# Folding the context LayerNorm scale into the value weights: work split between TensorE, VectorE and ScalarE, with the constants and semaphores that go with it

A Trainium2 kernel in raw Bass, reviewed for correctness before it was run.

## The reference

~~~python
import numpy as np
import jax
import jax.numpy as jnp
def _softmax(x, axis=-1):
    return jax.nn.softmax(x, axis=axis)
def _gelu(x):
    return jax.nn.gelu(x, approximate=True)
def _silu(x):
    return jax.nn.silu(x)
def _sigmoid(x):
    return jax.nn.sigmoid(x)
def _layernorm(x, axis=-1, eps=1e-05):
    m = jnp.mean(x, axis=axis, keepdims=True)
    v = jnp.var(x, axis=axis, keepdims=True)
    return (x - m) / jnp.sqrt(v + eps)
def _scatter_add(tgt, idx, src, axis=0):
    return tgt.at[idx].add(src)
def _segment_sum(src, seg, n):
    return jax.ops.segment_sum(src, seg, n)
kernel_name = 'mk_perceiver_d1_seqx_r4_df94c9'
def setup_inputs(seed: int=0):
    np.random.seed(seed)
    _w = jnp.asarray
    def _rec_inputs():
        import jax
        import jax.numpy as jnp
        _rk = jax.random.key(seed)
        x = -0.000929 + 1 * jax.random.normal(jax.random.fold_in(_rk, 1), (1, 128, 256), jnp.float32)
        _lenS = 128 - jax.random.randint(jax.random.fold_in(_rk, 7), (1,), 0, max(1, 128 // 4) + 1, jnp.int32)
        _lenS2 = 12544 - jax.random.randint(jax.random.fold_in(_rk, 8), (1,), 0, max(1, 12544 // 4) + 1, jnp.int32)
        _ctx_1024P = jax.random.normal(jax.random.fold_in(_rk, 11), (1, 16, 256), jnp.float32)
        _ctx_1024c = jax.random.dirichlet(jax.random.fold_in(_rk, 511), 0.3 * jnp.ones((16,), jnp.float32), (1, 12544))
        _ctx_1024t = jnp.einsum('bsk,bkd->bsd', _ctx_1024c, _ctx_1024P)
        _ctx_1024t = _ctx_1024t * jax.lax.rsqrt(jnp.mean(jnp.square(_ctx_1024t)) + 1e-12) * 0.953939
        ctx_1024 = -1.52775e-05 + 0.999936 * (_ctx_1024t + 0.3 * jax.random.normal(jax.random.fold_in(_rk, 611), (1, 12544, 256), jnp.float32))
        return (x, ctx_1024)
    x, ctx_1024 = _rec_inputs()
    def _L0_xattn_setup():
        import jax, jax.numpy as jnp
        import numpy as np
        DIM = 256
        H = 16
        D = 64
        INNER = H * D
        EPS = 1e-05
        def layernorm(x, w, b):
            mu = jnp.mean(x, axis=-1, keepdims=True)
            var = jnp.var(x, axis=-1, keepdims=True)
            return (x - mu) * jax.lax.rsqrt(var + EPS) * w + b
        key = jax.random.key(seed)
        ks = jax.random.split(key, 8)
        B, N, S = (4, 64, 2048)
        s = 1.0 / np.sqrt(DIM)
        return {'latents': jax.random.normal(ks[0], (B, N, DIM), jnp.float32), 'context': jax.random.normal(ks[1], (B, S, DIM), jnp.float32), 'ln_l_w': jnp.ones((DIM,), jnp.float32), 'ln_l_b': jnp.zeros((DIM,), jnp.float32), 'ln_c_w': jnp.ones((DIM,), jnp.float32), 'ln_c_b': jnp.zeros((DIM,), jnp.float32), 'Wq': jax.random.normal(ks[2], (DIM, INNER), jnp.float32) * s, 'Wkv': jax.random.normal(ks[3], (DIM, 2 * INNER), jnp.float32) * s, 'Wo': jax.random.normal(ks[4], (INNER, DIM), jnp.float32) * (1.0 / np.sqrt(INNER)), 'bo': jnp.zeros((DIM,), jnp.float32)}
    _L0_xattn_all = _L0_xattn_setup()
    _L0_xattn_in = {k: v for k, v in _L0_xattn_all.items() if k in ('ln_l_w', 'ln_l_b', 'ln_c_w', 'ln_c_b', 'Wq', 'Wkv', 'Wo', 'bo')}
    del _L0_xattn_all
    def _L0_attn_setup():
        import jax, jax.numpy as jnp
        import numpy as np
        EMBED = 256
        HEADS = 16
        HEAD_DIM = EMBED // HEADS
        RANK = 8
        ALPHA = 16
        SCALE_LORA = ALPHA / RANK
        def _lora_linear(x, W, b, A, B):
            return x @ W.T + b + SCALE_LORA * (x @ A.T @ B.T)
        key = jax.random.key(seed)
        ks = jax.random.split(key, 17)
        d = {'x': jax.random.normal(ks[0], (2, 512, EMBED), dtype=jnp.float32)}
        names = ['q', 'k', 'v', 'o']
        i = 1
        for n in names:
            d[f'W{n}'] = jax.random.normal(ks[i], (EMBED, EMBED), dtype=jnp.float32) * 0.02
            i += 1
            d[f'b{n}'] = jnp.zeros((EMBED,), dtype=jnp.float32)
            d[f'A{n}'] = jax.random.normal(ks[i], (RANK, EMBED), dtype=jnp.float32) * 0.02
            i += 1
            d[f'B{n}'] = jax.random.normal(ks[i], (EMBED, RANK), dtype=jnp.float32) * 0.02
            i += 1
        return d
    _L0_attn_all = _L0_attn_setup()
    _L0_attn_in = {k: v for k, v in _L0_attn_all.items() if k in ('Wq', 'bq', 'Aq', 'Bq', 'Wk', 'bk', 'Ak', 'Bk', 'Wv', 'bv', 'Av', 'Bv', 'Wo', 'bo', 'Ao', 'Bo')}
    del _L0_attn_all
    def _L0_ffn_setup():
        import jax, jax.numpy as jnp
        import numpy as np
        FP8_MAX = 448.0
        FP8 = jnp.float8_e4m3fn
        key = jax.random.key(seed)
        kx, kw, kb = jax.random.split(key, 3)
        B, S, D_in, D_out = (4, 2048, 256, 256)
        x = jax.random.normal(kx, (B, S, D_in), dtype=jnp.float32)
        w = jax.random.normal(kw, (D_out, D_in), dtype=jnp.float32) * 0.02
        weight_scale = jnp.maximum(jnp.max(jnp.abs(w)), 1e-12) / FP8_MAX
        weight = (w / weight_scale).astype(FP8)
        bias = jax.random.normal(kb, (D_out,), dtype=jnp.float32) * 0.01
        return {'x': x, 'weight': weight, 'weight_scale': weight_scale, 'bias': bias}
    _L0_ffn_all = _L0_ffn_setup()
    _L0_ffn_in = {k: v for k, v in _L0_ffn_all.items() if k in ('weight', 'weight_scale', 'bias')}
    del _L0_ffn_all
    return {'x': x, 'ctx_1024': ctx_1024, 'L0_xattn_ln_l_w': _L0_xattn_in['ln_l_w'], 'L0_xattn_ln_l_b': _L0_xattn_in['ln_l_b'], 'L0_xattn_ln_c_w': _L0_xattn_in['ln_c_w'], 'L0_xattn_ln_c_b': _L0_xattn_in['ln_c_b'], 'L0_xattn_Wq': _L0_xattn_in['Wq'], 'L0_xattn_Wkv': _L0_xattn_in['Wkv'], 'L0_xattn_Wo': _L0_xattn_in['Wo'], 'L0_xattn_bo': _L0_xattn_in['bo'], 'L0_attn_Wq': _L0_attn_in['Wq'], 'L0_attn_bq': _L0_attn_in['bq'], 'L0_attn_Aq': _L0_attn_in['Aq'], 'L0_attn_Bq': _L0_attn_in['Bq'], 'L0_attn_Wk': _L0_attn_in['Wk'], 'L0_attn_bk': _L0_attn_in['bk'], 'L0_attn_Ak': _L0_attn_in['Ak'], 'L0_attn_Bk': _L0_attn_in['Bk'], 'L0_attn_Wv': _L0_attn_in['Wv'], 'L0_attn_bv': _L0_attn_in['bv'], 'L0_attn_Av': _L0_attn_in['Av'], 'L0_attn_Bv': _L0_attn_in['Bv'], 'L0_attn_Wo': _L0_attn_in['Wo'], 'L0_attn_bo': _L0_attn_in['bo'], 'L0_attn_Ao': _L0_attn_in['Ao'], 'L0_attn_Bo': _L0_attn_in['Bo'], 'L0_ffn_weight': _L0_ffn_in['weight'], 'L0_ffn_weight_scale': _L0_ffn_in['weight_scale'], 'L0_ffn_bias': _L0_ffn_in['bias']}
def reference(x, ctx_1024, L0_xattn_ln_l_w, L0_xattn_ln_l_b, L0_xattn_ln_c_w, L0_xattn_ln_c_b, L0_xattn_Wq, L0_xattn_Wkv, L0_xattn_Wo, L0_xattn_bo, L0_attn_Wq, L0_attn_bq, L0_attn_Aq, L0_attn_Bq, L0_attn_Wk, L0_attn_bk, L0_attn_Ak, L0_attn_Bk, L0_attn_Wv, L0_attn_bv, L0_attn_Av, L0_attn_Bv, L0_attn_Wo, L0_attn_bo, L0_attn_Ao, L0_attn_Bo, L0_ffn_weight, L0_ffn_weight_scale, L0_ffn_bias):
    import jax
    import jax.numpy as jnp
    def _L0_xattn_ref(latents, context, ln_l_w, ln_l_b, ln_c_w, ln_c_b, Wq, Wkv, Wo, bo):
        import jax, jax.numpy as jnp
        import numpy as np
        DIM = 256
        H = 16
        D = 64
        INNER = H * D
        EPS = 1e-05
        def layernorm(x, w, b):
            mu = jnp.mean(x, axis=-1, keepdims=True)
            var = jnp.var(x, axis=-1, keepdims=True)
            return (x - mu) * jax.lax.rsqrt(var + EPS) * w + b
        b, n, _ = latents.shape
        s = context.shape[1]
        lat = layernorm(latents, ln_l_w, ln_l_b)
        ctx = layernorm(context, ln_c_w, ln_c_b)
        q = (lat @ Wq).reshape(b, n, H, D).transpose(0, 2, 1, 3)
        kv = ctx @ Wkv
        k, v = jnp.split(kv, 2, axis=-1)
        k = k.reshape(b, s, H, D).transpose(0, 2, 1, 3)
        v = v.reshape(b, s, H, D).transpose(0, 2, 1, 3)
        scale = D ** (-0.5)
        attn = jnp.einsum('bhnd,bhsd->bhns', q, k) * scale
        attn = jnp.clip(attn, -11.0, 11.0)
        attn = jax.nn.softmax(attn, axis=-1)
        out = jnp.einsum('bhns,bhsd->bhnd', attn, v)
        out = out.transpose(0, 2, 1, 3).reshape(b, n, INNER)
        return out @ Wo + bo
    def _L0_attn_ref(x, Wq, bq, Aq, Bq, Wk, bk, Ak, Bk, Wv, bv, Av, Bv, Wo, bo, Ao, Bo):
        import jax, jax.numpy as jnp
        import numpy as np
        EMBED = 256
        HEADS = 16
        HEAD_DIM = EMBED // HEADS
        RANK = 8
        ALPHA = 16
        SCALE_LORA = ALPHA / RANK
        def _lora_linear(x, W, b, A, B):
            return x @ W.T + b + SCALE_LORA * (x @ A.T @ B.T)
        N, S, _ = x.shape
        Q = _lora_linear(x, Wq, bq, Aq, Bq).reshape(N, S, HEADS, HEAD_DIM)
        K = _lora_linear(x, Wk, bk, Ak, Bk).reshape(N, S, HEADS, HEAD_DIM)
        V = _lora_linear(x, Wv, bv, Av, Bv).reshape(N, S, HEADS, HEAD_DIM)
        energy = jnp.einsum('nqhd,nkhd->nhqk', Q, K) / jnp.sqrt(jnp.float32(HEAD_DIM))
        attn = jax.nn.softmax(energy, axis=-1)
        out = jnp.einsum('nhqk,nkhd->nqhd', attn, V).reshape(N, S, EMBED)
        return _lora_linear(out, Wo, bo, Ao, Bo)
    def _L0_ffn_ref(x, weight, weight_scale, bias):
        import jax, jax.numpy as jnp
        import numpy as np
        FP8_MAX = 448.0
        FP8 = jnp.float8_e4m3fn
        amax = jnp.max(jnp.abs(x), axis=-1, keepdims=True)
        x_scale = jnp.maximum(amax, 1e-12) / FP8_MAX
        qinput = (x / x_scale).astype(FP8)
        A = qinput.astype(x.dtype) * x_scale
        Bm = weight.astype(x.dtype) * weight_scale
        out = jnp.einsum('bsk,nk->bsn', A, Bm) + bias
        return out.astype(x.dtype)
    x = x + _L0_xattn_ref(_layernorm(x, axis=-1), ctx_1024, L0_xattn_ln_l_w, L0_xattn_ln_l_b, L0_xattn_ln_c_w, L0_xattn_ln_c_b, L0_xattn_Wq, L0_xattn_Wkv, L0_xattn_Wo, L0_xattn_bo)
    x = x + _L0_attn_ref(_layernorm(x, axis=-1), L0_attn_Wq, L0_attn_bq, L0_attn_Aq, L0_attn_Bq, L0_attn_Wk, L0_attn_bk, L0_attn_Ak, L0_attn_Bk, L0_attn_Wv, L0_attn_bv, L0_attn_Av, L0_attn_Bv, L0_attn_Wo, L0_attn_bo, L0_attn_Ao, L0_attn_Bo)
    x = x + _L0_ffn_ref(_layernorm(x, axis=-1), L0_ffn_weight, L0_ffn_weight_scale, L0_ffn_bias)
    return x
_drawn_inputs = setup_inputs
def setup_inputs(seed=0):
    import zlib
    import numpy as np
    out = dict(_drawn_inputs(seed))
    spreads = {'L0_xattn_ln_l_w': (1.0, 0.2),
     'L0_xattn_ln_l_b': (0.0, 0.481),
     'L0_xattn_ln_c_w': (1.0, 0.2),
     'L0_xattn_ln_c_b': (0.0, 0.1),
     'L0_xattn_bo': (0.0, 0.1),
     'L0_attn_bq': (0.0, 0.8),
     'L0_attn_bk': (0.0, 2.0),
     'L0_attn_bv': (0.0, 0.291),
     'L0_attn_bo': (0.0, 0.41)}
    factors = {'L0_attn_Wq': 8.0,
     'L0_attn_Aq': 8.0,
     'L0_attn_Bq': 8.0,
     'L0_attn_Wk': 8.0,
     'L0_attn_Ak': 8.0,
     'L0_attn_Bk': 8.0,
     'L0_attn_Av': 8.0,
     'L0_attn_Bv': 7.918,
     'L0_attn_Ao': 8.0,
     'L0_attn_Bo': 8.0,
     'L0_ffn_bias': 27.822}
    for name, (base, spread) in spreads.items():
        noise = np.random.default_rng([zlib.crc32(name.encode()), seed]).standard_normal(out[name].shape)
        drawn = base * np.exp(spread * noise) if base else spread * noise
        out[name] = jnp.asarray(drawn.astype(out[name].dtype))
    for name, factor in factors.items():
        out[name] = (out[name] * factor).astype(out[name].dtype)
    return out
~~~

## The kernel before

This version passed the check below.

Parts that the change does not touch are left out, as marked.

~~~python
from contextlib import ExitStack
import numpy as np
import concourse.bass as bass
from concourse import mybir
ALU = mybir.AluOpType
ACT = mybir.ActivationFunctionType
AX_X = mybir.AxisListType.X
F32 = mybir.dt.float32
F32R = mybir.dt.float32r
BF16 = mybir.dt.bfloat16
U8 = mybir.dt.uint8
U16 = mybir.dt.uint16
I32 = mybir.dt.int32
FP16 = mybir.dt.float16
P = 128
EPS = 1e-5
FP8_MAX = 448.0
LORA_SCALE = 2.0
def perceiver_layer(
    nc, x, ctx, ln_l_w, ln_l_b, ln_c_w, ln_c_b, Wq, Wkv, Wo, bo,
    aWq, abq, aAq, aBq, aWk, abk, aAk, aBk, aWv, abv, aAv, aBv, aWo, abo, aAo, aBo,
    f_weight, f_scale, f_bias, out,
):
    _, N, D = x.shape
    S = ctx.shape[1]
    INNER = Wq.shape[1]
    H = 16
    DH = INNER // H
    KD = D // P
    MI = INNER // P
    TILES = S // P
    PAIRS = TILES // 2
    PASSES = 2
    HP = H // PASSES
    CH = 2
    CW = HP * P // CH
    HC = HP // CH
    ALL = PASSES * TILES
    SCALE = DH ** -0.5
    EXP_LO, EXP_HI = (float(np.float32(np.exp(np.float64(s)))) for s in (-11.0, 11.0))
    AH = 16
    AD = D // AH
    R = aAq.shape[0]
    HT = P // AD
    VW = DH + 1
    HB = 512 // VW
    assert N == P and S == TILES * P and TILES == 2 * PAIRS and D == 2 * P
    with ExitStack() as stack:
        def sb(name, shape, dt=F32):
            return stack.enter_context(nc.sbuf_tensor(name, shape, dt))
        def sem(name):
            return stack.enter_context(nc.semaphore(name))
        bank = [stack.enter_context(nc.psum_tensor(f"bank{n}", [P, 512], F32)) for n in range(8)]
        acc = [[bank[k * CH + c] for c in range(CH)] for k in range(KD)]
        sc_bank = bank[4:6]
        tr_bank = bank[6:8]
        ident = sb("ident", [P, P])
        identb = sb("identb", [P, P], BF16)
        ones = sb("ones", [P, D])
# ... lines 60 to 65 left out
        lat_w, lat_b = sb("lat_w", [P, KD]), sb("lat_b", [P, KD])
        ctx_w, ctx_b = sb("ctx_w", [P, KD]), sb("ctx_b", [P, KD])
        xn = sb("xn", [P, D])
        lat = sb("lat", [P, D])
# ... lines 70 to 90 left out
        sums = sb("sums", [P, KD, H * P])
        foldT = sb("foldT", [P, KD, D])
        neg_w_last = sb("neg_w_last", [P, 1])
        av = sb("av", [P, AH, AD + 1])
# ... lines 95 to 122 left out
        PROLOGUE_TILE = end[0] // D
# ... lines 124 to 127 left out
        a_pT = qTbd.rearrange("p m a q -> p (m a) q")
        wv = from_start(KD * INNER).rearrange("p (k n) -> p k n", k=KD)
        wo = from_start(MI * D).rearrange("p (m n) -> p m n", m=MI)
        bo_row = from_start(D, 1)
# ... lines 132 to 137 left out
        LATE_TILE = -(-used[0] // D)
        wvE = from_start(KD * H * VW).rearrange("p (k h v) -> p k h v", k=KD, h=H)
        awE = [from_start(KD * D).rearrange("p (k n) -> p k n", k=KD) for n in range(4)]
        x1, hn, x2, x2b, fn, fv, f_pow, f_magic, f_sum, y = (
# ... lines 142 to 152 left out
        s_late = sem("late_weights_loaded")
        s_const = sem("pool_constants_ready")
        s_dstep = sem("dve_step_done")
        s_pstep = sem("pool_step_done")
        s_var = sem("variance_ready")
        s_rstd = sem("rstd_ready")
        s_latn = sem("lat_normalised")
        s_latTp = sem("lat_transposed")
        s_latT = sem("latT_ready")
        s_wkTp = sem("wk_transposed")
        s_wkT = sem("wkT_ready")
        s_qTp = sem("qT_computed")
        s_qTtop = sem("qT_upper_heads_ready")
        s_qTbot = sem("qT_lower_heads_ready")
        s_qkp = sem("qk_computed")
        s_qkhi = sem("qk_hi_ready")
        s_qklo = sem("qk_lo_ready")
        s_tile = [sem(f"ctx_tile{b}_loaded") for b in range(2)]
        s_cvar = sem("ctx_variance_ready")
        s_crstd = sem("ctx_rstd_ready")
        s_z = sem("z_ready")
        s_zsplit = sem("z_split_ready")
        s_tr = sem("z_transposed")
        s_cT = sem("cT_stored")
        s_cTsplit = sem("cT_split_ready")
        s_scores = sem("scores_ready")
        s_exp = sem("exp_ready")
        s_psplit = sem("probs_split_ready")
        s_pv = sem("pv_done")
        s_save = [sem(f"sums_saved{c}") for c in range(CH)]
        s_foldT = sem("foldT_ready")
        s_wvp = sem("wvE_computed")
        s_wvE = sem("wvE_ready")
        s_wvden = sem("wvE_denominator_column_ready")
        s_zhi = sem("z_hi_ready")
        s_cst = sem("ctx_stats_ready")
        s_cag = sem("ctx_mean_var_ready")
        s_cth = sem("cT_hi_ready")
        s_phi = sem("probs_hi_ready")
        s_clip = sem("probs_clipped")
        s_heads = sem("head_outputs_computed")
        s_lora = sem("loraA_scaled")
        s_awp = [sem(f"attn_weights_{n}_computed") for n in "qkvo"]
        s_awE = [sem(f"attn_weights_{n}_ready") for n in "qkvo"]
        s_recip = sem("denominators_inverted")
        s_att = sem("head_outputs_normalised")
        s_attTp = sem("head_outputs_transposed")
        s_attT0 = sem("attT_heads_0_7_ready")
        s_attT1 = sem("attT_heads_8_15_ready")
        s_xattn = sem("cross_attention_computed")
        s_hn = sem("h_normalised")
        s_hTp = sem("h_transposed")
        s_hT = sem("hT_ready")
        s_akp = sem("self_k_computed")
        s_aqp = sem("self_q_computed")
        s_ak1 = sem("self_kT_heads_8_15_with_bias")
        s_avp = sem("self_v_computed")
        s_aqT = sem("self_qT_ready")
        s_akT = [sem(f"self_kT_half{m}_ready") for m in range(KD)]
# ... lines 212 to 233 left out
        LATE = 16 * (3 + 4 * 3 + 4 + 3)
        COLS = 16 * 4
# ... lines 236 to 246 left out
        AW_BANK = (4, 5, 3, 3)
        UNROLL = 4
        LOOPED = (PAIRS - 1 - 2) // UNROLL * UNROLL
# ... lines 250 to 258 left out
        def _(sp):
# ... lines 260 to 271 left out
            bias_all = bass.AP(f_bias.tensor, 0, [[0, P], [1, D]])
            late_loads = [(wv, wkv[:, :, INNER:2 * INNER]), (wo, rows(Wo)), (bo_row, row(bo))]
            for n, (w, a, b_) in enumerate(((aWq, aAq, aBq), (aWk, aAk, aBk), (aWv, aAv, aBv), (aWo, aAo, aBo))):
                late_loads += [(aw[n], rows(w)), (aa[n], a), (abT[n], b_.rearrange("d r -> r d"))]
# ... lines 276 to 281 left out
            FREE = LATE_TILE // 2 + 1
# ... lines 283 to 297 left out
        def _(pool):
            steps = [0]
            def const_step(ins):
                steps[0] += 1
                ins.then_inc(s_pstep, 1)
                pool.wait_ge(s_pstep, steps[0])
            const_step(pool.memset(ident[:, :], 0.0))
            pool.affine_select(out=ident[:, :], in_=ident[:, :], compare_op=ALU.not_equal, fill=1.0, base=0,
                               pattern=[[-1, P]], channel_multiplier=1).then_inc(s_const, 1)
            pool.memset(neg_half[:, :], -0.5).then_inc(s_const, 1)
            pool.memset(qTbd[:, :, :, :], 0.0).then_inc(s_const, 1)
            def inv_sqrt(n):
                pool.wait_ge(s_var, n)
                pool.tensor_tensor(rstd[:, :], veps[:, :], neg_half[:, :], ALU.pow).then_inc(s_rstd, 1)
            def ctx_rstd(g, b):
                pool.wait_ge(s_cvar, g + 1)
                pool.tensor_tensor(c_rstd[b][:, :], c_veps[b][:, :], neg_half[:, :], ALU.pow).then_inc(s_crstd, 1)
            const_step(pool.memset(ones[:, :], 1.0))
            inv_sqrt(1)
            inv_sqrt(2)
            for b in range(2):
                const_step(pool.memset(z_hi[b][:, D - 1:D].bitcast(F32), 1.0))
                const_step(pool.memset(z_lo[b][:, D - 1:D].bitcast(F32), 0.0))
            const_step(pool.memset(last_row[:, :], 0.0))
            pool.affine_select(out=last_row[:, :], in_=last_row[:, :], compare_op=ALU.not_equal, fill=1.0,
                               base=-(P - 1), pattern=[[0, 1]], channel_multiplier=1).then_inc(s_const, 1)
            const_step(pool.memset(head_mask[:, :], 1.0))
            const_step(pool.affine_select(out=head_mask[:, :], in_=head_mask[:, :], compare_op=ALU.is_ge, fill=0.0,
                                          base=0, pattern=[[-AD, HT]], channel_multiplier=1))
            pool.affine_select(out=head_mask[:, :], in_=head_mask[:, :], compare_op=ALU.is_ge, fill=0.0,
                               base=AD - 1, pattern=[[AD, HT]], channel_multiplier=-1).then_inc(s_const, 1)
            pool.memset(av[:, :, AD:AD + 1], 1.0).then_inc(s_const, 1)
            pool.memset(foldT[:, 0, P:D], 0.0).then_inc(s_const, 1)
            def split_z(g, b, first=False):
                pool.wait_ge(s_z, g + 1)
                if not first:
                    pool.wait_ge(s_pv, CH * (g - 1))
                pool.tensor_tensor(z_hi[b][:, 0:D - 1], z[b][:, 0:D - 1], ones[:, 0:D - 1], ALU.mult).then_inc(s_zhi, 1)
                pool.wait_ge(s_zhi, g + 1)
                pool.tensor_tensor(z_lo[b][:, 0:D - 1], z[b][:, 0:D - 1], z_hi[b][:, 0:D - 1].bitcast(F32),
                                   ALU.subtract).then_inc(s_zsplit, 1)
            for g in range(2):
                ctx_rstd(g, g)
            split_z(0, 0, first=True)
            ctx_rstd(2, 0)
            def pair(p, i):
                for b in range(2):
                    g = 2 * (p * PAIRS + i) + b
                    last = p == PASSES - 1 and isinstance(i, int)
                    if not (last and g + 1 >= ALL):
                        split_z(g + 1, 1 - b, first=(p == 0 and isinstance(i, int) and g == 0))
                    if not (last and g + 3 >= ALL):
                        ctx_rstd(g + 3, 1 - b)
            passes(pool, pair)
            inv_sqrt(3)
            pool.wait_ge(s_ak1, 1)
            pool.wait_ge(s_const, 6)
            pool.tensor_tensor(akT[:, 1, :, :], a_k1[:, :].unsqueeze(1).to_broadcast([P, HT, P]),
                               head_mask[:, :].unsqueeze(2).to_broadcast([P, HT, P]), ALU.mult).then_inc(s_akT[1], 1)
            inv_sqrt(4)
        @block.tensor
        def _(pe):
# ... lines 360 to 363 left out
            def transpose_z(g, b, first=False):
# ... lines 365 to 367 left out
                for k in range(KD):
                    ins = pe.transpose(tr_bank[b][:, k * P:(k + 1) * P], z[b][:, k * P:(k + 1) * P], ident[:, :])
                ins.then_inc(s_tr, 1)
            def scores(p, g, b, c, first=False):
                pe.wait_ge(s_cTsplit, g + 1)
                if not first:
                    pe.wait_ge(s_exp, CH * (g - 1) + c + 1)
                cols = slice(p * HP * P + c * CW, p * HP * P + (c + 1) * CW)
                for k in range(KD):
                    ins = mm3(sc_bank[c][:, :], cT_hi[b][:, k, :], cT_lo[b][:, k, :], qk_hi[:, k, cols],
                              qk_lo[:, k, cols], k == 0, k == KD - 1)
                ins.then_inc(s_scores, 1)
            def weighted_sum(g, b, c, start, stop, saved=0):
# ... lines 381 to 385 left out
                for k in range(KD):
                    ks = slice(k * P, (k + 1) * P)
                    ins = mm3(acc[k][c][:, :], z_hi[b][:, ks], z_lo[b][:, ks], p_hi[b][c][:, :], p_lo[b][c][:, :],
                              start, stop)
                ins.then_inc(s_pv, 1)
            pe.wait_ge(s_const, 1)
            pe.wait_ge(s_latn, 1)
            for k in range(KD):
                ins = pe.transpose(bank[4][:, k * P:(k + 1) * P], lat[:, k * P:(k + 1) * P], ident[:, :])
            ins.then_inc(s_latTp, 1)
            pe.wait_ge(s_wk, 16)
            for m in range(MI):
                for k in range(KD):
                    ins = pe.transpose(bank[m // 2][:, (m % 2) * D + k * P:(m % 2) * D + (k + 1) * P],
                                       wk[:, k, m * P:(m + 1) * P], ident[:, :])
                if m % 2 == 1:
                    ins.then_inc(s_wkTp, 1)
# ... lines 403 to 423 left out
                ins.then_inc(s_qkp, 1)
            pe.wait_ge(s_qklo, 4)
            for c in range(CH):
                scores(0, 0, 0, c, first=True)
            pe.wait_ge(s_qklo, 8)
            def pair(p, i):
                for b in range(2):
                    g = 2 * (p * PAIRS + i) + b
                    static = isinstance(i, int)
                    next_p = p + 1 if static and i == PAIRS - 1 and b == 1 else p
                    first = static and i == 0 and b == 0
                    last = static and i == PAIRS - 1 and b == 1
                    ended = static and p == PASSES - 1
                    for c in range(CH):
                        if c == 0 and p == 0 and not (static and i == PAIRS - 1):
                            transpose_z(g + 2, b)
                        if not (ended and g + 1 >= ALL):
                            scores(next_p, g + 1, 1 - b, c)
                        weighted_sum(g, b, c, first, last, saved=p * KD if first else 0)
            passes(pe, pair)
            pe.wait_ge(s_late, LATE)
            pe.wait_ge(s_foldT, 1)
            pe.wait_ge(s_exp, CH * ALL)
            pe.wait_ge(s_cT, TILES)
            for n in range(4):
                half, kd = n // 2, n % 2
                for k in range(KD):
                    ins = pe.matmul(bank[4 + n][:, :], foldT[:, k, kd * P:(kd + 1) * P],
                                    wv[:, k, half * 512:(half + 1) * 512], start=(k == 0), stop=(k == KD - 1))
                ins.then_inc(s_wvp, 1)
            for c in range(CH):
                pe.wait_ge(s_save[c], PASSES * KD)
            for h in range(H):
                if h % (H // 2) == 0:
                    pe.wait_ge(s_wvden, 1)
                    pe.wait_ge(s_wvE, 2 + 2 * (h // (H // 2)))
                o = bank[h // HB][:, (h % HB) * VW:(h % HB + 1) * VW]
                for k in range(KD):
                    ins = pe.matmul(o, sums[:, k, h * P:(h + 1) * P], wvE[:, k, h, :], start=(k == 0),
                                    stop=(k == KD - 1))
                if h % HB == HB - 1 or h == H - 1:
                    ins.then_inc(s_heads, 1)
            def effective_weights(n):
                for k in range(KD):
                    for m in range(KD):
                        dst = bank[AW_BANK[n]][:, k * D + m * P:k * D + (m + 1) * P]
                        pe.matmul(dst, aw[n][:, m, k * P:(k + 1) * P], ident[:, :], start=True, stop=False,
                                  is_transpose=True)
                        ins = pe.matmul(dst, aa[n][:, k * P:(k + 1) * P], abT[n][:, m * P:(m + 1) * P],
                                        start=False, stop=True)
                ins.then_inc(s_awp[n], 1)
            for m in range(MI):
                if m in (0, MI - 1):
                    pe.wait_ge(s_att, 2 if m == 0 else 3)
                ins = pe.transpose(bank[4 + m // 4][:, (m % 4) * P:(m % 4 + 1) * P],
                                   att[:, :, :].rearrange("p h d -> p (h d)")[:, m * P:(m + 1) * P], ident[:, :])
                if m % 4 == 3:
                    ins.then_inc(s_attTp, 1)
            pe.matmul(bank[0][:, 0:D], ones_row[:, :], bo_row[:, :], start=True, stop=False)
            for m in range(MI):
                if m == 0:
                    pe.wait_ge(s_attT0, 1)
# ... lines 486 to 493 left out
            for k in range(KD):
                ins = pe.transpose(bank[1][:, k * P:(k + 1) * P], hn[:, k * P:(k + 1) * P], ident[:, :])
            ins.then_inc(s_hTp, 1)
            pe.wait_ge(s_hT, 1)
# ... lines 498 to 505 left out
            for n in range(4):
                m, half = n // 2, n % 2
                if half == 0:
                    pe.wait_ge(s_akT[m], 1)
                pe.matmul(bank[4 + n][:, :], aqT[:, m, :],
                          akT[:, m, 4 * half:4 * half + 4, :].rearrange("p h t -> p (h t)"),
                          start=True, stop=True).then_inc(s_ascore, 1)
            effective_weights(2)
            def transposed_probs(n):
                pe.wait_ge(s_aexp, n + 1)
                for j in range(4):
                    ins = pe.transpose(bank[n][:, j * P:(j + 1) * P], a_p[:, 4 * n + j, :], ident[:, :])
                ins.then_inc(s_apTp, 1)
            transposed_probs(0)
# ... lines 520 to 536 left out
            for k in range(KD):
                ins = pe.transpose(bank[5][:, k * P:(k + 1) * P],
                                   ao[:, :, :].rearrange("p h d -> p (h d)")[:, k * P:(k + 1) * P], ident[:, :])
            ins.then_inc(s_aoTp, 1)
            pe.matmul(bank[6][:, 0:D], ones_row[:, :], abo_row[:, :], start=True, stop=False)
# ... lines 542 to 564 left out
        def _(act):
            for dst, src in ((lat_w, ln_l_w), (lat_b, ln_l_b), (ctx_w, ln_c_w), (ctx_b, ln_c_b)):
                act.dma_start(dst[:, :], col(src), allow_slow_non_contiguous=True).then_inc(s_cols, 16)
            act.wait_ge(s_const, 2)
            act.activation(warm[:, :], neg_half[:, :], ACT.Exp)
            def store_cT(b, i):
                for k in range(KD):
                    ins = act.activation(cT_all[:, bass.ds(2 * i + b, 1), k, :],
                                         tr_bank[b][:, k * P:(k + 1) * P].unsqueeze(1), ACT.Identity,
                                         bias=ctx_b[:, k:k + 1], scale=ctx_w[:, k:k + 1])
                ins.then_inc(s_cT, 1)
            def exps(g, c, first=False, transposed=None):
                if transposed is not None:
                    act.wait_ge(s_tr, transposed)
                act.wait_ge(s_scores, CH * g + c + 1)
# ... lines 580 to 587 left out
            for n in range(0, 4, 2):
# ... lines 589 to 591 left out
                act.copy(wkT[:, 2 * n:2 * n + 2, :], bank[n][:, :].rearrange("p (m d) -> p m d", m=2))\
                   .then_inc(s_wkT, 1)
            act.wait_ge(s_const, 3)
            for n in range(2):
                act.wait_ge(s_qTp, n + 1)
                act.copy(qTbd[0:DH, 4 * n:4 * n + 4, 0, :],
                         bank[4 + n][0:DH, :].rearrange("p (m q) -> p m q", m=4)).then_inc(s_qTtop, 1)
            for b in range(2):
                act.wait_ge(s_tr, b + 1)
                store_cT(b, 0)
            for n in range(8):
                mm, k = n // KD, n % KD
                act.wait_ge(s_qkp, n + 1)
                act.copy(qk_hi[:, k, mm * 512:(mm + 1) * 512], bank[n % 4][:, :]).then_inc(s_qkhi, 1)
            exps(0, 0, first=True)
            exps(0, 1, first=True)
            def pair(p, i):
                for b in range(2):
                    g = 2 * (p * PAIRS + i) + b
                    static = isinstance(i, int)
                    ended = static and p == PASSES - 1
                    store = p == 0 and not (static and i == PAIRS - 1)
                    if not (ended and g + 1 >= ALL):
                        exps(g + 1, 0, transposed=g + 3 if store else None)
                    if store:
                        store_cT(b, i + 1)
                    if static and i == PAIRS - 1 and b == 1:
                        act.wait_ge(s_pv, CH * g + 1)
                        for k in range(KD):
                            act.copy(sums[:, k, p * HP * P:p * HP * P + CW], acc[k][0][:, :]).then_inc(s_save[0], 1)
                    if not (ended and g + 1 >= ALL):
                        exps(g + 1, 1)
            passes(act, pair)
            for n in range(4):
                half, kd = n // 2, n % 2
                act.wait_ge(s_wvp, n + 1)
                act.copy(wvE[:, kd, 8 * half:8 * half + 8, 0:DH],
                         bank[4 + n][:, :].rearrange("p (h d) -> p h d", h=8)).then_inc(s_wvE, 1)
            def effective_weights(n):
                act.wait_ge(s_awp[n], 1)
                act.copy(awE[n][:, :, :], bank[AW_BANK[n]][:, :].rearrange("p (k d) -> p k d", k=KD))\
                   .then_inc(s_awE[n], 1)
            def self_exp(n):
                act.wait_ge(s_ashift, n + 1)
                act.activation(a_p[:, 4 * n:4 * n + 4, :], a_p[:, 4 * n:4 * n + 4, :], ACT.Exp,
                               scale=AD ** -0.5).then_inc(s_aexp, 1)
            act.wait_ge(s_attTp, 1)
            act.copy(attT[:, 0:4, :], bank[4][:, :].rearrange("p (m q) -> p m q", m=4)).then_inc(s_attT0, 1)
            effective_weights(1)
            effective_weights(0)
            act.wait_ge(s_late, LATE)
            act.wait_ge(s_akp, 1)
            act.activation(a_k1[:, :], bank[1][:, P:2 * P], ACT.Identity, bias=abk_col[:, 1:2], scale=1.0)\
               .then_inc(s_ak1, 1)
            act.wait_ge(s_aqp, 1)
            for m in range(KD):
                ins = act.activation(aqT[:, m, :], bank[2][:, m * P:(m + 1) * P], ACT.Identity,
                                     bias=abq_col[:, m:m + 1], scale=1.0)
            ins.then_inc(s_aqT, 1)
            self_exp(0)
            self_exp(1)
            effective_weights(2)
            self_exp(2)
            self_exp(3)
            act.wait_ge(s_avp, 1)
            act.wait_ge(s_const, 6)
            act.copy(av[:, :, 0:AD], bank[5][:, 0:D].rearrange("p (h d) -> p h d", h=AH)).then_inc(s_av, 1)
            act.wait_ge(s_apTp, 3)
# ... lines 660 to 668 left out
        def _(dve):
# ... lines 670 to 675 left out
            def normalise(dst, src):
                nvar[0] += 1
                link(dve.bn_stats(stats[:, :], src[:, :]))
                link(dve.bn_aggr(mv[:, :], stats[:, :]))
                dve.tensor_scalar(veps[:, :], mv[:, 1:2], EPS, None, ALU.add).then_inc(s_var, 1)
                dve.wait_ge(s_rstd, nvar[0])
                return dve.tensor_scalar(dst[:, :], src[:, :], mv[:, 0:1], rstd[:, 0:1], ALU.subtract, ALU.mult)
            dve.wait_ge(s_x, 16)
            link(normalise(xn, x_sb))
# ... lines 685 to 692 left out
            def tile_veps(g, b):
                dve.wait_ge(s_cag, g + 1)
                dve.tensor_scalar(c_veps[b][:, :], c_mv[b][:, 1:2], EPS, None, ALU.add).then_inc(s_cvar, 1)
            def tile_z(g, b, first=False, transposed=None):
                dve.wait_ge(s_crstd, g + 1)
                if not first:
                    if transposed is not None:
                        dve.wait_ge(s_tr, transposed)
                    dve.wait_ge(s_zsplit, g - 1)
                dve.tensor_scalar(z[b][:, :], x_tile[b][:, :], c_mv[b][:, 0:1], c_rstd[b][:, 0:1], ALU.subtract,
                                  ALU.mult).then_inc(s_z, 1)
            def split_cT_hi(p, g, b, i, first=False):
                if not first:
                    dve.wait_ge(s_scores, CH * (g - 1))
                if p == 0:
                    dve.wait_ge(s_cT, g + 1)
                dve.tensor_scalar(cT_hi[b][:, :, :].unsqueeze(1), cT_all[:, bass.ds(2 * i + b, 1), :, :], 1.0, None,
                                  ALU.mult).then_inc(s_cth, 1)
            def split_cT_lo(g, b, i):
                dve.wait_ge(s_cth, g + 1)
                dve.tensor_tensor(cT_lo[b][:, :, :].unsqueeze(1), cT_all[:, bass.ds(2 * i + b, 1), :, :],
                                  cT_hi[b][:, :, :].unsqueeze(1).bitcast(F32), ALU.subtract).then_inc(s_cTsplit, 1)
            def clip_hi(g, b, c, first=False, stats_of=None):
                dve.wait_ge(s_exp, CH * g + c + 1)
                if not first:
                    dve.wait_ge(s_pv, CH * (g - 2) + c + 1)
                dve.tensor_scalar(p_hi[b][c][:, :], ex[c][:, :], EXP_LO, EXP_HI, ALU.max, ALU.min).then_inc(s_phi, 1)
                if stats_of is not None:
                    dve.wait_ge(s_cst, stats_of + 1)
                dve.tensor_scalar(ex[c][:, :], ex[c][:, :], EXP_LO, EXP_HI, ALU.max, ALU.min).then_inc(s_clip, 1)
# ... lines 723 to 733 left out
            for n in range(1, 4, 2):
                dve.wait_ge(s_wkTp, n + 1)
                dve.wait_ge(s_wkT, n)
                dve.tensor_copy(wkT[:, 2 * n:2 * n + 2, :], bank[n][:, :].rearrange("p (m d) -> p m d", m=2))\
                   .then_inc(s_wkT, 1)
            dve.wait_ge(s_const, 3)
            for n in range(2):
                dve.wait_ge(s_qTp, n + 1)
                dve.wait_ge(s_qTtop, n + 1)
                dve.tensor_copy(qTbd[DH:P, 4 * n:4 * n + 4, 1, :],
                                bank[4 + n][DH:P, :].rearrange("p (m q) -> p m q", m=4)).then_inc(s_qTbot, 1)
            for g in range(2):
                split_cT_hi(0, g, g, 0, first=True)
# ... lines 747 to 750 left out
            for n in range(8):
                if n == 4:
                    tile_z(2, 0, transposed=1)
                mm, k = n // KD, n % KD
                cols = slice(mm * 512, (mm + 1) * 512)
                dve.wait_ge(s_qkp, n + 1)
                dve.wait_ge(s_qkhi, n + 1)
                dve.tensor_tensor(qk_lo[:, k, cols], bank[n % 4][:, :], qk_hi[:, k, cols].bitcast(F32), ALU.subtract)\
                   .then_inc(s_qklo, 1)
            for c in range(CH):
                clip_hi(0, 0, c, first=True)
                split_p_lo(0, 0, c)
            def pair(p, i):
                for b in range(2):
# ... lines 765 to 771 left out
                    start = static and g == 0
                    over = static and i == PAIRS - 1
                    if more3:
                        tile_stats(gp + 2 + b, 1 - b)
                    if static and i == 0 and b == 0 and p > 0:
                        save_chunk1(p - 1)
                    if more1:
                        clip_hi(g + 1, 1 - b, 0, first=start, stats_of=g + 3 if more3 else None)
                    if more3:
                        tile_aggr(g + 3, 1 - b, waited=True)
                    if more1:
                        split_p_lo(g + 1, 1 - b, 0)
                    if more3:
                        tile_veps(g + 3, 1 - b)
                    if more2:
                        ni = 0 if over else i + 1
                        split_cT_hi(1 if over else p, g + 2, b, ni)
                        split_cT_lo(g + 2, b, ni)
                    if more3:
                        tile_z(g + 3, 1 - b, transposed=None if p else min(g + 2, TILES) if static else g + 2)
                    if more1:
                        clip_hi(g + 1, 1 - b, 1, first=start)
                        split_p_lo(g + 1, 1 - b, 1)
                    if static and p == PASSES - 1 and i == PAIRS - 3 and b == 0:
                        fold_weights()
            def fold_weights():
                dve.wait_ge(s_const, 7)
                dve.wait_ge(s_cols, COLS)
                dve.tensor_copy(identb[:, :], ident[:, :])
                link(dve.scalar_tensor_tensor(neg_w_last[:, :], ctx_w[:, 1:2], -1.0, last_row[:, :], ALU.mult, ALU.mult))
                dve.tensor_scalar(foldT[:, 0, 0:P], ident[:, :], ctx_w[:, 0:1], None, ALU.mult)
                dve.tensor_scalar(foldT[:, 1, 0:P], ident[:, :], 0.0, neg_w_last[:, 0:1], ALU.mult, ALU.add)
                link(dve.tensor_scalar(foldT[:, 1, P:D], ident[:, :], ctx_w[:, 1:2], neg_w_last[:, 0:1], ALU.mult, ALU.add))
                for k in range(KD):
                    ins = dve.tensor_copy(foldT[:, k, D - 1:D], ctx_b[:, k:k + 1])
                ins.then_inc(s_foldT, 1)
            def save_chunk1(p):
                dve.wait_ge(s_pv, CH * TILES * (p + 1))
                for k in range(KD):
                    dve.tensor_copy(sums[:, k, p * HP * P + CW:(p + 1) * HP * P], acc[k][1][:, :])\
                       .then_inc(s_save[1], 1)
            passes(dve, pair)
            dve.memset(wvE[:, 0, :, DH:VW], 0.0)
            dve.tensor_copy(wvE[:, 1, :, DH:VW], last_row[:, 0:1].unsqueeze(1).to_broadcast([P, H, 1])).then_inc(s_wvden, 1)
            save_chunk1(PASSES - 1)
            def fp8_weights():
                link(dve.tensor_copy(f_u[:, :, :], f_bytes[:, :, :]))
                dve.tensor_scalar(f_mag[:, :, :], f_u[:, :, :], 0x7F, 7, ALU.bitwise_and, ALU.logical_shift_left)
                link(dve.tensor_scalar(f_sgn[:, :, :], f_u[:, :, :], 0x80, 8, ALU.bitwise_and, ALU.logical_shift_left))
                link(dve.tensor_tensor(f_h[:, :, :], f_mag[:, :, :], f_sgn[:, :, :], ALU.bitwise_or))
                dve.tensor_scalar(f_w[:, :, :], f_h[:, :, :].bitcast(FP16), 256.0, None, ALU.mult).then_inc(s_fw, 1)
            def per_head(t, n, w):
                return t.unsqueeze(2).to_broadcast([P, n, w])
            dve.wait_ge(s_late, LATE)
            dve.tensor_scalar(aa_all, aa_all, LORA_SCALE, None, ALU.mult).then_inc(s_lora, 1)
            fp8_weights()
            banks_of = [range(j, min(j + HB, H)) for j in range(0, H, HB)]
            for j, hs in enumerate(banks_of):
                o = bank[j][:, 0:len(hs) * VW].rearrange("p (h v) -> p h v", v=VW)
                dve.wait_ge(s_heads, j + 1)
                dve.reciprocal(recip[:, hs[0]:hs[-1] + 1].unsqueeze(2), o[:, :, DH:VW]).then_inc(s_recip, 1)
                dve.wait_ge(s_recip, j + 1)
                dve.tensor_tensor(att[:, hs[0]:hs[-1] + 1, :], o[:, :, 0:DH],
                                  per_head(recip[:, hs[0]:hs[-1] + 1], len(hs), DH), ALU.mult).then_inc(s_att, 1)
            dve.wait_ge(s_attTp, 2)
            dve.tensor_copy(attT[:, 4:8, :], bank[5][:, :].rearrange("p (m q) -> p m q", m=4)).then_inc(s_attT1, 1)
            dve.wait_ge(s_xattn, 1)
            link(dve.tensor_tensor(x1[:, :], x_sb[:, :], bank[0][:, 0:D], ALU.add))
            normalise(hn, x1).then_inc(s_hn, 1)
            dve.wait_ge(s_hTp, 1)
            dve.tensor_copy(hT[:, :, :], bank[1][:, 0:D].rearrange("p (k q) -> p k q", k=KD)).then_inc(s_hT, 1)
            dve.wait_ge(s_akp, 1)
            dve.scalar_tensor_tensor(akT[:, 0, :, :], bank[3][:, 0:P].unsqueeze(1).to_broadcast([P, HT, P]),
                                     abk_col[:, 0:1], per_head(head_mask[:, :], HT, P), ALU.add, ALU.mult)\
               .then_inc(s_akT[0], 1)
            for n in range(4):
                s_view = bank[4 + n][:, :].rearrange("p (h t) -> p h t", h=4)
                dve.wait_ge(s_ascore, n + 1)
                dve.tensor_reduce(a_max[:, 4 * n:4 * n + 4], s_view, AX_X, ALU.max).then_inc(s_amax, 1)
                dve.wait_ge(s_amax, n + 1)
                dve.tensor_tensor(a_p[:, 4 * n:4 * n + 4, :], s_view, per_head(a_max[:, 4 * n:4 * n + 4], 4, P),
                                  ALU.subtract).then_inc(s_ashift, 1)
# ... lines 854 to 859 left out
            link(dve.reciprocal(a_recip[:, :].unsqueeze(2), o[:, :, AD:AD + 1]))
            dve.tensor_tensor(ao[:, :, :], o[:, :, 0:AD], per_head(a_recip[:, :], AH, AD), ALU.mult).then_inc(s_ao, 1)
            dve.wait_ge(s_aoTp, 1)
            dve.tensor_copy(aoT[:, :, :], bank[5][:, 0:D].rearrange("p (k q) -> p k q", k=KD)).then_inc(s_aoT, 1)
            dve.wait_ge(s_attn, 1)
            link(dve.tensor_tensor(x2[:, :], x1[:, :], bank[6][:, 0:D], ALU.add))
            link(normalise(fn, x2))
            link(dve.tensor_reduce(amax[:, :], fn[:, :], AX_X, ALU.max, apply_absolute_value=True))
            link(dve.tensor_scalar(f_xs[:, :], amax[:, :], 1e-12, 1.0 / FP8_MAX, ALU.max, ALU.mult))
            link(dve.reciprocal(f_inv[:, :], f_xs[:, :]))
            link(dve.tensor_scalar(fv[:, :], fn[:, :], f_inv[:, 0:1], None, ALU.mult))
            link(dve.tensor_scalar(f_pow[:, :].bitcast(I32), fv[:, :].bitcast(I32), 0x7F800000, None, ALU.bitwise_and))
            link(dve.tensor_scalar(f_magic[:, :], f_pow[:, :], 2.0 ** -6, 1.5 * 2.0 ** 20, ALU.max, ALU.mult))
            link(dve.tensor_tensor(f_sum[:, :], fv[:, :], f_magic[:, :], ALU.add))
            dve.tensor_tensor(f_q[:, :], f_sum[:, :], f_magic[:, :], ALU.subtract).then_inc(s_fq, 1)
            dve.tensor_tensor(f_row_scale[:, :], f_xs[:, :], f_ws[:, :], ALU.mult)
            link(dve.tensor_tensor(x2b[:, :], x2[:, :], f_b[:, :], ALU.add))
            dve.wait_ge(s_ffn, 1)
            dve.scalar_tensor_tensor(y[:, :], bank[1][:, 0:D], f_row_scale[:, 0:1], x2b[:, :], ALU.mult, ALU.add)\
               .then_inc(s_y, 1)
_INS = ['x', 'ctx_1024', 'L0_xattn_ln_l_w', 'L0_xattn_ln_l_b', 'L0_xattn_ln_c_w', 'L0_xattn_ln_c_b', 'L0_xattn_Wq',
# ... lines 881 to 884 left out
_OUTS = [((1, 128, 256), 'float32')]
def kernel(**inputs):
# ... lines 887 to 890 left out
    for name in _INS:
        a = np.ascontiguousarray(inputs[name])
        arrays[f"in_{name}_dram"] = a
        args.append(nc.dram_tensor(f"in_{name}_dram", a.shape, mybir.dt.from_np(a.dtype), kind="ExternalInput").ap())
    for i, (shape, dtype) in enumerate(_OUTS):
        dt = mybir.dt.from_np(np.dtype(dtype))
        args.append(nc.dram_tensor(f"out_{i}_dram", shape, dt, kind="ExternalOutput").ap())
# ... lines 898 to 901 left out
~~~

## The change

The value weights are folded with the context LayerNorm's scale and bias before the per-head output matmuls. For the upper 128 rows the diagonal scale need not go through an fp32 matmul, so TensorE keeps only the rank-one correction and VectorE forms `wv * ctx_w + correction` in one `scalar_tensor_tensor`. ScalarE then copies only the lower rows out of PSUM. The ready semaphore is split by producing engine, and the zero block of `foldT` moves from GpSimd to VectorE.

~~~diff
--- before.py
+++ after.py
@@ -181,9 +181,10 @@
         s_pv = sem("pv_done")
         s_save = [sem(f"sums_saved{c}") for c in range(CH)]
         s_foldT = sem("foldT_ready")
         s_wvp = sem("wvE_computed")
-        s_wvE = sem("wvE_ready")
+        s_wvE0 = sem("wvE_upper_rows_ready")
+        s_wvE1 = sem("wvE_lower_rows_ready")
         s_wvden = sem("wvE_denominator_column_ready")
         s_zhi = sem("z_hi_ready")
         s_cst = sem("ctx_stats_ready")
         s_cag = sem("ctx_mean_var_ready")
@@ -326,9 +327,8 @@
                                           base=0, pattern=[[-AD, HT]], channel_multiplier=1))
             pool.affine_select(out=head_mask[:, :], in_=head_mask[:, :], compare_op=ALU.is_ge, fill=0.0,
                                base=AD - 1, pattern=[[AD, HT]], channel_multiplier=-1).then_inc(s_const, 1)
             pool.memset(av[:, :, AD:AD + 1], 1.0).then_inc(s_const, 1)
-            pool.memset(foldT[:, 0, P:D], 0.0).then_inc(s_const, 1)
             def split_z(g, b, first=False):
                 pool.wait_ge(s_z, g + 1)
                 if not first:
                     pool.wait_ge(s_pv, CH * (g - 1))
@@ -446,18 +446,19 @@
             pe.wait_ge(s_exp, CH * ALL)
             pe.wait_ge(s_cT, TILES)
             for n in range(4):
                 half, kd = n // 2, n % 2
-                for k in range(KD):
+                for k in range(1 - kd, KD):
                     ins = pe.matmul(bank[4 + n][:, :], foldT[:, k, kd * P:(kd + 1) * P],
-                                    wv[:, k, half * 512:(half + 1) * 512], start=(k == 0), stop=(k == KD - 1))
+                                    wv[:, k, half * 512:(half + 1) * 512], start=(k == 1 - kd), stop=(k == KD - 1))
                 ins.then_inc(s_wvp, 1)
             for c in range(CH):
                 pe.wait_ge(s_save[c], PASSES * KD)
             for h in range(H):
                 if h % (H // 2) == 0:
                     pe.wait_ge(s_wvden, 1)
-                    pe.wait_ge(s_wvE, 2 + 2 * (h // (H // 2)))
+                    pe.wait_ge(s_wvE0, 1 + h // (H // 2))
+                    pe.wait_ge(s_wvE1, 1 + h // (H // 2))
                 o = bank[h // HB][:, (h % HB) * VW:(h % HB + 1) * VW]
                 for k in range(KD):
                     ins = pe.matmul(o, sums[:, k, h * P:(h + 1) * P], wvE[:, k, h, :], start=(k == 0),
                                     stop=(k == KD - 1))
@@ -621,13 +622,13 @@
                             act.copy(sums[:, k, p * HP * P:p * HP * P + CW], acc[k][0][:, :]).then_inc(s_save[0], 1)
                     if not (ended and g + 1 >= ALL):
                         exps(g + 1, 1)
             passes(act, pair)
-            for n in range(4):
+            for n in (1, 3):
                 half, kd = n // 2, n % 2
                 act.wait_ge(s_wvp, n + 1)
                 act.copy(wvE[:, kd, 8 * half:8 * half + 8, 0:DH],
-                         bank[4 + n][:, :].rearrange("p (h d) -> p h d", h=8)).then_inc(s_wvE, 1)
+                         bank[4 + n][:, :].rearrange("p (h d) -> p h d", h=8)).then_inc(s_wvE1, 1)
             def effective_weights(n):
                 act.wait_ge(s_awp[n], 1)
                 act.copy(awE[n][:, :, :], bank[AW_BANK[n]][:, :].rearrange("p (k d) -> p k d", k=KD))\
                    .then_inc(s_awE[n], 1)
@@ -794,13 +795,13 @@
                         split_p_lo(g + 1, 1 - b, 1)
                     if static and p == PASSES - 1 and i == PAIRS - 3 and b == 0:
                         fold_weights()
             def fold_weights():
-                dve.wait_ge(s_const, 7)
+                dve.wait_ge(s_const, 6)
                 dve.wait_ge(s_cols, COLS)
                 dve.tensor_copy(identb[:, :], ident[:, :])
                 link(dve.scalar_tensor_tensor(neg_w_last[:, :], ctx_w[:, 1:2], -1.0, last_row[:, :], ALU.mult, ALU.mult))
-                dve.tensor_scalar(foldT[:, 0, 0:P], ident[:, :], ctx_w[:, 0:1], None, ALU.mult)
+                dve.memset(foldT[:, 0, P:D], 0.0)
                 dve.tensor_scalar(foldT[:, 1, 0:P], ident[:, :], 0.0, neg_w_last[:, 0:1], ALU.mult, ALU.add)
                 link(dve.tensor_scalar(foldT[:, 1, P:D], ident[:, :], ctx_w[:, 1:2], neg_w_last[:, 0:1], ALU.mult, ALU.add))
                 for k in range(KD):
                     ins = dve.tensor_copy(foldT[:, k, D - 1:D], ctx_b[:, k:k + 1])
@@ -823,8 +824,15 @@
             def per_head(t, n, w):
                 return t.unsqueeze(2).to_broadcast([P, n, w])
             dve.wait_ge(s_late, LATE)
             dve.tensor_scalar(aa_all, aa_all, LORA_SCALE, None, ALU.mult).then_inc(s_lora, 1)
+            for half in range(2):
+                cols = slice(half * 512, (half + 1) * 512)
+                dve.wait_ge(s_wvp, 2 * half + 1)
+                dve.scalar_tensor_tensor(wvE[:, 0, 8 * half:8 * half + 8, 0:DH],
+                                         wv[:, 0, cols].rearrange("p (h d) -> p h d", h=8), ctx_w[:, 0:1],
+                                         bank[4 + 2 * half][:, :].rearrange("p (h d) -> p h d", h=8),
+                                         ALU.mult, ALU.add).then_inc(s_wvE0, 1)
             fp8_weights()
             banks_of = [range(j, min(j + HB, H)) for j in range(0, H, HB)]
             for j, hs in enumerate(banks_of):
                 o = bank[j][:, 0:len(hs) * VW].rearrange("p (h v) -> p h v", v=VW)
~~~

## The check

The check is the build for the chip, then a run in the instruction-level simulator with its race detector on. The run must end, and the outputs must be finite and agree with the reference within bounds. The ways it can end:

A. it passes
B. a data race: two accesses to the same memory (SBUF, PSUM or DRAM) that nothing orders, a PSUM bank conflict among them
C. a semaphore race: a wait that different increments can meet, or an increment or clear that is not ordered with a wait and can change what the wait sees
D. deadlock or hang: instructions wait on each other for ever, whether the build finds the cycle, the simulator stops, or the run times out
E. NaN or inf turns up in an output or on the way
F. wrong values: finite, but they differ from the reference by more than the check allows
G. a read of memory that was never written or still holds another tile's data, or an access out of bounds
H. the build refuses the kernel: no space, an operand or instruction that the hardware rules do not allow, or a check of the builder such as low-precision accumulation
I. the chip stops the program with an error

## The review, before the run

**Algebra.** Before, upper row j was `w0[j]*wv[0][j]`, from the diagonal in `foldT[:, 0, 0:P]`, plus the correction from `foldT[:, 1, 0:P]`. That block is zero except for row 127, which holds `-w_last`. `range(1 - kd, KD)` gives k=1 for kd=0 and k=0,1 for kd=1. VectorE adds `wv[:, 0, cols] * ctx_w[:, 0:1]` with `ALU.mult, ALU.add`. The operand order matches the existing `y` call (in0, scalar, in1). The sum is the same and stays in fp32.

**Accumulation flags.** `start=(k == 1 - kd)` is true at k=1 for kd=0, where `stop` is true as well. For kd=1 it is true at k=0. Each n has its own bank, so no group clears another group's bits.

**Uninitialised reads.** `foldT[:, 0, 0:P]` is no longer written. The only visible reader took it at kd=0, k=0, and that matmul is gone. The blocks still read are `[:,1,0:P]`, `[:,0,P:D]` and `[:,1,P:D]`, and `fold_weights` writes all three.

**Write order inside `foldT`.** The VectorE memset of `[:, 0, P:D]` overlaps the later copy into column D-1. The `link` on `foldT[:, 1, P:D]` stands between them, so a later instruction of the same engine is waited on first. `f_mag` already relies on that pattern: it has no increment, and a read follows the link on `f_sgn`. TensorE reads after `s_foldT`, which the last copy increments.

**`s_const`.** The remaining increments are ident 1, neg_half 2, qTbd 3, last_row 4, head_mask 5 and av 6. `dve.wait_ge(s_const, 6)` can be met and covers ident and last_row. The other visible waits ask for 1, 2, 3 and 6. A wait for 7 in an omitted line would hang, but the seventh increment announced only the `foldT` memset.

**Ready semaphores.** VectorE increments `s_wvE0` twice. ScalarE increments `s_wvE1` twice, for n=1 and n=3. TensorE waits for 1 and 1 at h=0, then 2 and 2 at h=8. Each semaphore has one producer, so no wait can be met by the wrong engine's increment. Sharing one count between two unordered engines would have been the danger, and the split avoids it.

**Banks 4 to 7.** TensorE fills them after `s_exp` reaches `CH * ALL` and `s_cT` reaches `TILES`. VectorE waits for `s_wvp` at `2 * half + 1`, that is 1 and 3, and reads banks 4 and 6. ScalarE waits for 2 and 4 and reads banks 5 and 7. No two engines share a bank at once. Banks 4 and 5 are next written by the attention transposes, which TensorE issues after the h=8 waits, so both readers have finished.

**`wv`, `ctx_w`, `wvE`.** VectorE has passed `s_late` at `LATE` before reading `wv`, and `s_cols` in `fold_weights` before reading `ctx_w`. `wvE` lies over context storage that VectorE itself read in the passes, and the write now follows `s_wvp`. The denominator columns DH:VW and the k=1 half are disjoint bytes. `from_start` hands out `wv` and `wvE` one after the other, so input and output should not overlap.

**Operand rules.** Output, `wv` view and bank view are all [128, 8, 64]. One tensor input is in PSUM, which is within the limit of one for VectorE in the Trainium skill's "PSUM — Partial Sum Buffer" page. All operands start at partition 0.

**Deadlock.** VectorE finishes `save_chunk1(PASSES - 1)` and the late-load wait before waiting on `s_wvp`. TensorE needs only earlier VectorE work (`s_foldT`, the splits) to reach those increments. The head loop's need for `s_save[1]` is already met by then. `fp8_weights` and the `s_heads` waits come after the new loop, so no cycle forms.

**Least trusted place.** The new VectorE loop with its bank and count arithmetic deserves the least trust, followed by the lowered `s_const` count. Both work out with numbers.

Chances: A 93%, B 2%, C 1%, D 1%, E 0.5%, F 1%, G 0.5%, H 1%, I 0%.

Forecast: A

## The result

The version passed the check.

## Which parts matter

Each of these was run through the same check:

- the change without its part at lines 330 to 452 (from `pool.memset(foldT[:, 0, P:D], 0.0).then_inc(s_const, 1)`) of the kernel before: read memory that it had not written, or went out of bounds ("RuntimeError: Attempt to read data for sbuf tensor foldT (id: 59) accessed memory that's uninitialized")

## Why

**Dropped diagonal block.** `fold_weights` no longer writes `foldT[:, 0, 0:P]`. In the earlier version it held the diagonal, and the visible reader was the value-fold matmul at kd=0, k=0. The new loop `for k in range(1 - kd, KD):` runs only k=1 for kd=0, so that read is gone.

One run decides this. With the part at lines 330 to 452 left out, so that the old matmul loop and the GpSimd memset both stay, the check stopped with "Attempt to read data for sbuf tensor foldT (id: 59) accessed memory that's uninitialized". The message names neither the instruction nor the columns. The old matmul loop over `range(KD)` is the visible read that fits. The write therefore must not be removed while the read stays.

**Why kd=1 keeps both blocks.** The last column of both blocks receives `ctx_b` through `foldT[:, k, D - 1:D]`. That column belongs to the lower output rows. For kd=0 the k=1 block holds `neg_w_last`, which is non-zero only in the last partition. The matmul therefore gives the correction alone, and VectorE adds `wv[:, 0, cols] * ctx_w[:, 0:1]`. The sum is the old one.

**Start flag.** `start=(k == 1 - kd)` opens each group at its first matmul. Had `k == 0` stayed, the kd=0 groups would have had no opening matmul. By the Trainium skill's "PSUM — Partial Sum Buffer" page, such a matmul adds to old data wherever the written bit is set. Banks 4 and 6 had earlier held scores and transposes (not run).

**Zero block.** `dve.memset(foldT[:, 0, P:D], 0.0)` and the later copy into column D-1 touch the same bytes. Between them stands the `link` on `foldT[:, 1, P:D]`. The body of `link` is left out above; its use suggests a wait on VectorE's own step semaphore. Moving the memset below that link would have left two overlapping writes close together with no visible wait (not run).

**Count of `s_const`.** Removing the GpSimd memset removes the seventh increment. The six that remain are ident, neg_half, qTbd, last_row, head_mask and av. `dve.wait_ge(s_const, 6)` matches them. A wait left at 7 could never be met (not run).

**Ready counts.** VectorE increments `s_wvE0` for half 0 and half 1. ScalarE increments `s_wvE1` for n=1 and n=3. TensorE waits for 1 on each at h=0 and for 2 on each at h=8. With one shared semaphore, a wait for 2 at h=0 could have been met by ScalarE's two copies while the upper rows were still unwritten (not run).

**Banks 4 to 7.** Before the fold matmuls TensorE waits on `s_exp` at `CH * ALL` and on `s_cT` at `TILES`, so ScalarE's reads of the score and transpose banks are over. `dve.wait_ge(s_wvp, 2 * half + 1)` gives 1 and 3, the counts for banks 4 and 6. ScalarE waits for 2 and 4, the counts for banks 5 and 7. The attention transposes write banks 4 and 5 only after TensorE's waits at h=8.

**Not settled.** The passing run covers the whole change. Only the `foldT` read was tested by leaving a part out. The slips on the flag, the memset position, the `s_const` count and the shared semaphore rest on reading. The bodies of `from_start` and `link` are not printed, so the placement of `wvE` over older storage rests on the pass.

## On a chip

By the PSUM page cited above, a chip raises an error when two engines touch one bank and quadrant at once. The waits on `s_wvp`, `s_wvE0` and `s_wvE1` help to prevent that, but no chip run is shown. Nothing shown says whether the change is faster.

## The review in hindsight

The forecast was right. The deciding step was the paragraph on uninitialised reads. It noted that `foldT[:, 0, 0:P]` "is no longer written", found its reader at kd=0, k=0, and checked that "that matmul is gone". The run with that part left out fails on exactly this tensor, so it was the right suspicion to close. The counts for `s_const`, `s_wvp` and the two ready semaphores were also worked out with numbers and agree with the pass.

At least two statements went beyond the printed code. "`wvE` lies over context storage that VectorE itself read in the passes" depends on `from_start`, whose body is left out, and so does the view that `wv` and `wvE` should not overlap. The ordering that the first of them then gives could have been counted out: `s_wvp` follows `s_exp` at `CH * ALL`, which follows the scores, which follow `s_cTsplit`.

The algebra paragraph listed k=0,1 for kd=1 without saying why k=0 must stay there. The reason is the `ctx_b` column at D-1.

## What to carry to other kernels

When a change stops writing part of a buffer, list every reader of that part and check that each is gone; here, keeping the old reader made the run stop on uninitialised memory. When the first matmul of an accumulation group is skipped, move the start flag to the new first one, because without it the group can add to what the bank held before. When an increment is removed or a producer is split in two, recount every wait on that semaphore.
